# A change to a kernel

A Trainium2 kernel in raw Bass. Each change is traced through the code before it is run; then its result is given, and at the end why.

## The inputs

From the reference program:

~~~python
kernel_name = 'mk_gnn_resnorm_d2_gnn_r32_2594b8'
~~~

The reference program's inputs, by name, type and shape:

~~~text
x: float32 [3125, 16]
src: int32 [103125]
dst: int32 [103125]
edge_attr_13: float32 [103125, 13]
L0_gnn_W1: float32 [16, 16]
L0_gnn_b1: float32 [16]
L0_gnn_W2: float32 [16, 16]
L0_gnn_b2: float32 [16]
L1_gnn_fnet_w1: float32 [13, 32]
L1_gnn_fnet_b1: float32 [32]
L1_gnn_fnet_w2: float32 [32, 256]
L1_gnn_fnet_b2: float32 [256]
L1_gnn_gru_w_ih: float32 [48, 16]
L1_gnn_gru_w_hh: float32 [48, 16]
L1_gnn_gru_b_ih: float32 [48]
L1_gnn_gru_b_hh: float32 [48]
~~~

## The kernel

This version passes the check below. Parts that the changes do not touch are left out, as marked.

~~~python
import concourse.bass as bass
from concourse import mybir
from contextlib import ExitStack
NODES, FEAT, EDGES, EDGE_FEAT, HIDDEN = 3125, 16, 103125, 13, 32
P = 128
NT = 25
ALL = 816
PADS = ALL * P - EDGES
FAR = NODES + -(-PADS // P)
ECH = 12
ECHUNKS = ALL // ECH
SUB = 3
# ... lines 13 to 15 left out
CH = 14
# ... lines 17 to 21 left out
PE_MAX = CH - min(POOL_T)
POOL_MAX = max(POOL_T)
PAIRS = (PE_MAX + 1) // 2
KEYS, LOWS = 2, 13
EC = PE_MAX * P
WIN = 6
# ... lines 28 to 33 left out
GATES = 3 * FEAT
# ... lines 35 to 37 left out
TW = CH // 2 * QW
# ... lines 39 to 41 left out
GROUP = 8
DEG, GCN1, GCN2, GRU1, GRU2 = range(5)
EARLY = 20
EARLY_CHUNKS = CHUNKS - 5
HALVES = ((0, 2 * GROUP), (2 * GROUP, NT))
def gnn_kernel(nc, x_in, xg_in, src_in, src_flat, dst_in, first_in, edge_t, w1_in, b1_in, gw1_in, gb1_in, gw2_in, gb2_in,
               w2_in, b2_in, w2_pair, b2_pair, fold_in, wih_in, whh_in, bih_in, gate_bias_in, ident_in, iota_in, wide_in, twice_h, twice_l, slot_in, keys_in, out):
    f32, i32, bf16, f16 = mybir.dt.float32, mybir.dt.int32, mybir.dt.bfloat16, mybir.dt.float16
    ALU, ACT, AX = mybir.AluOpType, mybir.ActivationFunctionType, mybir.AxisListType
    ds = bass.ds
    ctx = ExitStack()
    with ctx:
        def sb(name, shape, dt=f32):
            return ctx.enter_context(nc.sbuf_tensor(name, shape, dt))
        def sem(name):
            return ctx.enter_context(nc.semaphore(name))
# ... lines 58 to 60 left out
        def carve(floats, parts=P):
            at = taken[0]
# ... lines 63 to 81 left out
        x1 = carve(NT * FEAT).rearrange("p (t f) -> p t f", f=FEAT)
# ... lines 83 to 94 left out
        rings = sb("rings", [P, 5 * ALL + GROUP * FEAT + P])
        hot_h = [rings[:, s * HOT_H:(s + 1) * HOT_H].bitcast(bf16).rearrange("p (j h e) -> p j h e", h=P, e=2) for s in range(2)]
        hot_l = [rings[:, 2 * HOT_H + s * HOT_L:2 * HOT_H + (s + 1) * HOT_L].bitcast(bf16)
                 .rearrange("p (j m e) -> p j m e", m=LS * WIN, e=2) for s in range(2)]
        dst_f, src_f, l_f, rel_f, base_f = (rings[:, k * ALL:(k + 1) * ALL] for k in range(5))
        gw1_blocks = rings[:, 5 * ALL:5 * ALL + GROUP * FEAT]
        slot_matrix = rings[0:CH + 1, 5 * ALL + GROUP * FEAT:5 * ALL + GROUP * FEAT + P]
        key_f, key_p = rings[:, 0:ALL], rings[:, ALL:2 * ALL]
        whh_blocks = rings[:, ALL:ALL + GROUP * GATES]
        wih_blocks = rings[:, ALL + GROUP * GATES:ALL + 2 * GROUP * GATES]
        assert 2 * GROUP * GATES <= ALL
        at = 2 * ALL
        low_f = rings[:, at:at + ALL // 2].bitcast(bf16)
        key_f16 = rings[:, at + ALL // 2:at + ALL].bitcast(f16)
        at += ALL
        x0, z = (rings[:, at + k * NT * FEAT:at + (k + 1) * NT * FEAT].rearrange("p (t f) -> p t f", f=FEAT) for k in range(2))
# ... lines 111 to 120 stand in the diff
        key_ln = sb("key_ln", [P, ALL], bf16)
        rel = sb("rel", [P, ALL], bf16)
        carry_key = sb("carry_key", [P, SUBS], bf16)
        edges_sb = [sb(f"edges_sb{s}", [MLP_ROWS, 2 * P]) for s in range(2)]
        w1_blocks = sb("w1_blocks", [MLP_ROWS, MLP_T * HIDDEN])
# ... lines 126 to 132 stand in the diff
        gw2_blocks = sb("gw2_blocks", [P, GROUP * FEAT])
        gb = [sb("gb1", [P, FEAT]), sb("gb2", [P, FEAT])]
        bih = sb("bih", [P, GATES])
# ... lines 136 to 148 left out
        dinv = sb("dinv", [P, NT, 1])
# ... lines 150 to 156 left out
        psum = [ctx.enter_context(nc.psum_tensor(f"psum{i}", [128, 1024], f32)) for i in range(4)]
        bank = [psum[i // 2][:, (i % 2) * 512:(i % 2) * 512 + 512] for i in range(8)]
        adj_sum = [bank[u][:, 0:LS * W].rearrange("p (l n) -> p l n", n=W) for u in range(PER)]
        mlp_bank, base_bank, xw_bank, count_bank = bank[4:6], bank[4:6], bank[6], bank[7]
        sum_bank, slot_bank, place_bank, pick_bank = bank[0], bank[2], bank[3], bank[4:8] + bank[1:2]
# ... lines 162 to 178 left out
        fast_step = sem("fast_step")
# ... lines 180 to 188 left out
        hidden_stored = [sem(f"hidden_stored{s}") for s in range(2)]
        xw_done = sem("xw_done")
        x0_in = sem("x0_in")
        flat_in = sem("flat_in")
        whh_in_place = sem("whh_in_place")
# ... lines 194 to 196 left out
        parts_ready = sem("parts_ready")
        gcn_parts_ready = sem("gcn_parts_ready")
# ... lines 199 to 204 stand in the diff
        gates_kept = sem("gates_kept")
        gather_turn = sem("gather_turn")
        load_turn = sem("load_turn")
        gathered = [[sem(f"gathered{g}_{s}") for s in range(4)] for g in range(2)]
# ... lines 209 to 242 left out
        table_half = sem("table_half")
        table_ready = sem("table_ready")
        table_stored = sem("table_stored")
# ... lines 246 to 256 left out
        out_ready = sem("out_ready")
        out_stored = sem("out_stored")
        N_CONSTS = 17
        SORTED = "the general path is taken unless the nodes of every sub-chunk lie in order and within its columns"
# ... lines 261 to 267 stand in the diff
                step(c, c % 2, c % 4, c // 4 + 1)
            with nc.Fori(0, CHUNKS // 4 - 2, engines=[eng.engine], hint_back_edge=True) as i:
# ... lines 270 to 273 left out
        def steps_of_two(eng, step):
            for c in range(2):
                step(c, c, 1)
            with nc.Fori(0, ECHUNKS // 2 - 2, engines=[eng.engine], hint_back_edge=True) as i:
                for k in range(2, 4):
                    step(i * 2 + k, k % 2, i + 2)
            for c in range(ECHUNKS - 2, ECHUNKS):
# ... lines 281 to 292 left out
        def _(sp):
# ... lines 294 to 296 left out
            loads = [(ident[:, :], ident_in), (iota[:, :], iota_in), (iota_h[:, :], twice_h), (iota_l[:, :], twice_l),
                     (slot_matrix, slot_in), (turned[:, :], xg_in), (gw1_blocks, gw1_in), (keys[:, :], keys_in),
# ... lines 299 to 303 left out
            for to, what in loads:
                sp.dma_start(to, what).then_inc(consts_in, 16)
# ... lines 306 to 311 left out
            def store_hidden(c, s):
                sp.wait_ge(hidden_ready, c + 1)
                sp.sem_inc(load_turn, 1)
                sp.dma_start(hidden_dram[:, ds(c * EW, EW)], fresh[s]).then_inc(hidden_stored[s], 16)
# ... lines 316 to 325 left out
            store_hidden(ECHUNKS - 1, 1)
            def load_keys(g, c, r):
# ... lines 328 to 331 left out
                sp.dma_start(key_row[r][:, 0:w], keys_flat[:, ds(c * (CH * P) + POOL_T[r] * P, w)].to_broadcast([P, w])
# ... lines 333 to 338 left out
            def turn_nodes(g, t0, t1, done):
                for t in range(t0, t1):
                    at = t % GROUP * FEAT
                    sp.dma_start(turned[at:at + FEAT, t // GROUP * P:(t // GROUP + 1) * P], acc[:, t * P:(t + 1) * P]).then_inc(done, 16)
            for k in range(GCN1, GRU2 + 1):
                g = k - GRU1
                if k == GRU1:
                    with sp.If(general < 1):
                        sp.wait_ge(gcn_done, 2 * len(GCN_BANKS))
                        for c in range(2):
                            load_keys(0, c, c)
# ... lines 350 to 355 stand in the diff
                    sp.dma_start(x0.rearrange("p t f -> p (t f)"), x_in).then_inc(x0_in, 16)
                    with sp.If(general < 1):
# ... lines 358 to 361 left out
                        sp.wait_ge(keys_stored, 16)
                    sp.nop()
# ... lines 364 to 371 stand in the diff
                            if within(c, 2):
                                load_keys(g, c + 2, (r + 2) % 4)
# ... lines 374 to 392 left out
                    sp.nop()
                    sp.wait_ge(node_free, g + 1)
                    turn_nodes(g, EARLY, NT, late_turned)
            sp.wait_ge(table_stored, 64)
            for h, (t0, t1) in enumerate(HALVES):
                sp.wait_ge(out_ready, h + 1)
                sp.dma_start(out[:, t0 * FEAT:t1 * FEAT], z[:, t0:t1, :].rearrange("p t f -> p (t f)")).then_inc(out_stored, 16)
            sp.wait_ge(out_stored, 16 * len(HALVES))
        @block.gpsimd
        def _(pool):
            pool.wait_ge(flag_ready, 1)
            general = pool.value_load(flag_i[0:1, 0:1], min_val=0, max_val=1)
            for ph in range(GCN1, GRU2 + 1):
                g = ph - GRU1
                pool.wait_ge(table_stored, 16 * ph)
# ... lines 408 to 427 left out
                pool.nop()
        @block.scalar
        def _(act):
            act.wait_ge(flag_ready, 1)
            general = act.value_load(flag_i[0:1, 0:1], min_val=0, max_val=1)
            def keep_adjacency(c, s, m):
                _, first = nc.values_load_multi_w_load_instructions(
                    offs[32:33, ds(c * PER, PER)], engines=[act.engine], min_val=0, max_val=AC - W,
                    skip_runtime_bounds_check_because=SORTED)
                for u in range(PER):
                    act.wait_ge(adj_summed, c * PER + (u + 1))
                    if later(c, 1) or u > 0:
# ... lines 440 to 448 stand in the diff
                if g == 0:
                    act.wait_ge(window_ready, c + 1)
                nc.scalar.activation(window[s], window_all[:, ds(c * SLOTS, SLOTS)], ACT.Copy).then_inc(window_copied, 1)
# ... lines 452 to 454 left out
                nc.scalar.activation(window_shows, window[s], ACT.Copy).then_inc(window_shown, 1)
            def copy_sums(g, c, s):
# ... lines 457 to 459 left out
                nc.scalar.activation(sums_sb[s], sum_bank[:, 0:TW + SLOTS], ACT.Copy).then_inc(sums_copied, 1)
            def copy_msg(g, c, s):
# ... lines 462 to 464 left out
                nc.scalar.activation(msg_sb[s][:, 0:HALF], slot_bank[:, 0:HALF], ACT.Copy).then_inc(msg_copied, 1)
            def copy_slots(g, c, s):
# ... lines 467 to 469 left out
                nc.scalar.activation(slots_sb[s], place_bank[:, 0:FEAT], ACT.Copy).then_inc(slots_copied, 1)
            def make_near_hot(g, c, s, r, n):
# ... lines 472 to 475 left out
                nc.scalar.activation(key_far[0][:, 0:w], key_row[r][:, 0:w], ACT.Abs, bias=keys[:, 0:1], scale=-1.0).then_inc(key_near_made, 1)
# ... lines 477 to 480 left out
                nc.scalar.activation(key_far[1][:, 0:w], key_row[r][:, 0:w], ACT.Abs, bias=keys[:, 1:2], scale=-1.0).then_inc(key_far_made, 1)
            def make_far_hot(g, c, s, r):
                w = (CH - POOL_T[r]) * P
                act.wait_ge(key_far_made, c + (1 + g * CHUNKS))
                nc.scalar.activation(key_hot[s][:, EC:EC + w], key_far[1][:, 0:w], ACT.Relu, bias=ones[:, 0:1], scale=-1.0).then_inc(key_hot_ready, 1)
# ... lines 486 to 491 left out
            for ph in range(DEG, GRU2 + 1):
                g = ph - GRU1
                with act.If(general < 1):
                    if ph == DEG:
                        steps_of_two(act, keep_adjacency)
                    elif ph >= GRU1:
# ... lines 498 to 506 left out
                        def step(c, s, r, n):
# ... lines 508 to 515 left out
                            elif g == 0:
# ... lines 517 to 526 left out
                with act.Else():
                    if ph >= GRU1:
                        keep_turned(2 + g)
                        keep_gates(g)
                        with act.Fori(0, TILES) as t:
                            act.wait_ge(g_transposed, t + (2 + g * TILES))
                            nc.scalar.activation(g_hidden_t, bank[7][0:HIDDEN, 256:256 + P], ACT.Copy).then_inc(g_hidden_ready, 1)
                act.nop()
                if ph == GCN1:
                    keep_turned(1)
                if ph >= GRU1:
                    for h, (t0, t1) in enumerate(HALVES):
                        act.wait_ge(rz_in, 2 * g + h + 1)
                        nc.scalar.activation(gate_i[:, t0:t1, 0:32], gate_i[:, t0:t1, 0:32], ACT.Sigmoid).then_inc(rz_out, 1)
# ... lines 541 to 548 stand in the diff
        def _(dve):
            chained = [0, 0, 0]
            def link(ins):
                chained[0] += 1
                ins.then_inc(v_step, 1)
                dve.wait_ge(v_step, chained[0])
            def link_fast(ins):
                chained[1] += 1
                ins.then_inc(fast_step, 1)
                dve.wait_ge(fast_step, chained[1])
            def link_general(ins):
                chained[2] += 1
                ins.then_inc(general_step, 1)
                dve.wait_ge(general_step, chained[2])
# ... lines 563 to 576 left out
            def over_128(to, what, link):
                link(nc.vector.tensor_scalar(to, what, -63.5, 1.0 / P, ALU.add, ALU.mult))
# ... lines 579 to 585 left out
            half = ALL // 2
# ... lines 587 to 624 left out
            nc.vector.tensor_reduce(stat[:, 0, :], worst[:, :], AX.X, ALU.max).then_inc(flags_sum, 1)
# ... lines 626 to 628 left out
            dve.nop().then_inc(flag_ready, 1)
# ... lines 630 to 652 left out
            def relu_hidden(c, s, m):
                dve.wait_ge(mlp_done, c + 1)
                if later(c, 2):
                    dve.wait_ge(hidden_stored[s], m * 16 - 16)
# ... lines 657 to 663 left out
            def add_placed(g, c, s, first):
# ... lines 665 to 668 left out
                nc.vector.tensor_tensor(nodes, nodes, place_bank[0:FEAT, SPAN:2 * SPAN], ALU.add).then_inc(added, 1)
            def make_lows(c):
                of = low_f[:, ds(c * CH, 2 * CH)].rearrange("p (c j o) -> p c j o", j=CH, o=1)[:, :, CH - PE_MAX:CH, :]
                nc.vector.tensor_tensor(low_hot[:, ds(c * PE_MAX, 2 * PE_MAX), 0:LOWS].rearrange("p (c j) b -> p c j b", c=2),
                                        of.to_broadcast([P, 2, PE_MAX, LOWS]),
                                        iota[:, 0:LOWS].rearrange("p (c o b) -> p c o b", c=1, o=1).to_broadcast([P, 2, PE_MAX, LOWS]),
                                        ALU.is_equal).then_inc(low_ready, 2)
            def make_windows(c):
                of = rel[:, ds(c * CH, 2 * CH)].rearrange("p (j o) -> p j o", o=1)
                nc.vector.tensor_tensor(window_all[:, ds(c * SLOTS, 2 * SLOTS)].rearrange("p (j n) -> p j n", n=WIN), of.to_broadcast([P, 2 * CH, WIN]),
                                        iota[:, 0:WIN].rearrange("p (o n) -> p o n", o=1).to_broadcast([P, 2 * CH, WIN]),
                                        ALU.is_equal).then_inc(window_ready, 2)
            def pick_low(g, c, s, r):
# ... lines 682 to 688 left out
                for j in range(0, mine, 2):
# ... lines 690 to 692 left out
                    nc.vector.tensor_tensor(
                        picked[:, j:j + m, :, :], pick_bank[j // 2][:, 0:m * LOWS * FEAT].rearrange("p (j b f) -> p j f b", j=m, f=FEAT),
                        low.rearrange("p j (o b) -> p j o b", o=1).to_broadcast([P, m, FEAT, LOWS]), ALU.mult
                    ).then_inc(picked_low, pair_count(r, j))
                dve.wait_ge(picked_low, pairs_until(g, c) + PAIRS)
                nc.vector.tensor_reduce(xsrc[r][:, POOL_T[r]:CH, :], picked[:, 0:mine, :, :], AX.X, ALU.add).then_inc(xsrc_ready, 1)
            def split(of, to, left, link):
                link(nc.vector.tensor_copy(to(0), of))
                link(nc.vector.tensor_tensor(left, of, to(0), ALU.subtract))
# ... lines 702 to 708 stand in the diff
                    dve.wait_ge(placed, c + (g * CHUNKS - 1))
                nc.vector.tensor_scalar(place[s], iota[:, 0:SPAN], slot_node[:, ds(c, 1)], None,
                                        ALU.is_equal).then_inc(place_ready, 1)
            def widen(g, c, s, r, n):
# ... lines 713 to 717 left out
                nc.vector.tensor_tensor(
                    xwin[s].rearrange("p (j n i) -> p j n i", n=WIN, i=FEAT),
                    xsrc[r].rearrange("p j (o i) -> p j o i", o=1).to_broadcast([P, CH, WIN, FEAT]),
                    window_shows.rearrange("p (j n o) -> p j n o", n=WIN, o=1).to_broadcast([P, CH, WIN, FEAT]),
# ... lines 722 to 728 stand in the diff
                link(nc.vector.tensor_scalar(mean, mean, 1.0 / FEAT, None, ALU.mult))
                link(nc.vector.tensor_tensor(rows_y, rows_y, mean.to_broadcast([P, n, FEAT]), ALU.subtract))
# ... lines 731 to 740 stand in the diff
                return nc.vector.tensor_tensor(gate_i[:, t0:t1, :], bank[4 + k][:, 0:(t1 - t0) * GATES].rearrange("p (t g) -> p t g", g=GATES),
                                               inv_deg[:, t0:t1, :].to_broadcast([P, t1 - t0, GATES]), ALU.mult)
            def open_gates(t0, t1):
                gates = gate_i[:, t0:t1, :]
                nc.vector.tensor_tensor(gates[:, :, 0:32], gates[:, :, 0:32], gate_h[:, t0:t1, 0:32], ALU.add).then_inc(rz_in, 1)
                link(nc.vector.tensor_tensor(gates[:, :, 32:48], gates[:, :, 32:48], over_nodes(bih[:, 32:48], t1 - t0), ALU.add))
            def new_values(t0, t1, turn):
                new = gate_n[:, t0:t1, 0:16]
                dve.wait_ge(rz_out, turn)
                link(nc.vector.tensor_tensor(new, gate_i[:, t0:t1, 0:16], gate_h[:, t0:t1, 32:48], ALU.mult))
                nc.vector.tensor_tensor(new, new, gate_i[:, t0:t1, 32:48], ALU.add).then_inc(n_in, 1)
            def blend(to, t0, t1, turn):
                rows_y, new = y[:, t0:t1, :], gate_n[:, t0:t1, 0:16]
                dve.wait_ge(n_out, turn)
                link(nc.vector.tensor_tensor(rows_y, table[:, t0:t1, :], new, ALU.subtract))
                link(nc.vector.tensor_tensor(rows_y, rows_y, gate_i[:, t0:t1, 16:32], ALU.mult))
                link(nc.vector.tensor_tensor(to[:, t0:t1, :], rows_y, new, ALU.add))
            def general_tiles(ph):
                g = ph - GRU1
                with dve.Fori(0, TILES) as t:
                    dve.wait_ge(g_blocks, t + (1 + ph * TILES))
                    if ph > DEG:
                        nc.vector.tensor_copy(g_idx, gidx[:, ds(t, 1)]).then_inc(g_idx_ready, 1)
                    for b in range(BLOCKS):
                        last = nc.vector.tensor_scalar(wide[:, b * BLK:(b + 1) * BLK], block_iota, float(b * BLK),
                                                       dst_f[:, ds(t, 1)], ALU.add, ALU.is_equal)
                    last.then_inc(g_wide_ready, 1)
                    if ph > DEG:
                        dve.wait_ge(g_gathered[ph], t * 16 + 16)
                    if ph >= GRU1:
                        dve.wait_ge(g_weights, t + (1 + g * TILES))
                        nc.vector.tensor_tensor(g_prod, bank[7][:, 0:FEAT * FEAT].rearrange("p (i o) -> p i o", o=FEAT),
                                                g_x.rearrange("p (i o) -> p i o", o=1).to_broadcast([P, FEAT, FEAT]),
                                                ALU.mult).then_inc(g_prod_ready, 1)
                        dve.wait_ge(g_prod_ready, t + (2 + g * TILES))
                        nc.vector.tensor_reduce(g_msg, g_prod.rearrange("p i o -> p o i"), AX.X, ALU.add).then_inc(g_msg_ready, 1)
                    dve.wait_ge(g_blocks, t + (2 + ph * TILES))
                    dve.wait_ge(g_added, t + (1 + ph * TILES))
                    for b in range(BLOCKS):
                        part = acc[:, b * BLK:(b + 1) * BLK]
                        last = nc.vector.tensor_tensor(part, part, bank[b][0:FEAT, 0:BLK], ALU.add)
                    last.then_inc(g_added, 1)
                dve.wait_ge(g_added, 1 + (ph + 1) * TILES)
# ... lines 784 to 792 stand in the diff
                    if ph == DEG:
                        steps_of_two(dve, edge_step)
                        relu_hidden(ECHUNKS - 1, 1, ECHUNKS // 2)
                        dve.wait_ge(adj_kept, SUBS)
                        nc.vector.memset(adj[:, :, FAR:AC], 0.0).then_inc(tail_zero, 1)
# ... lines 798 to 804 stand in the diff
                            over_128(key_p, key_f, link_fast)
                            link_fast(nc.vector.scalar_tensor_tensor(key_f, key_p, -float(P), key_f, ALU.mult, ALU.add))
                            link_fast(nc.vector.tensor_scalar(key_p, key_p, float(LOWS), float(P), ALU.is_ge, ALU.mult))
                            nc.vector.tensor_tensor(key_f16, key_f, key_p, ALU.add).then_inc(keys_made, 1)
                            dve.wait_ge(sources_in, 16)
                            link_fast(nc.vector.tensor_copy(key_p, key_p.bitcast(i32)))
                            over_128(key_f, key_p, link_fast)
                            link_fast(nc.vector.tensor_scalar(key_p, key_f, float(LOWS), float(LOWS), ALU.is_ge, ALU.mult))
# ... lines 813 to 821 stand in the diff
                                add_placed(g, c - 3, 1 - s, window_first(c - 3))
                            widen(g, c, s, r, n)
# ... lines 824 to 840 left out
                        link_fast(take_gates(g, 0))
                        add_placed(g, CHUNKS - 2, 0, firsts[1])
                        link_fast(take_gates(g, 1))
                        add_placed(g, CHUNKS - 1, 1, firsts[2])
                        dve.wait_ge(added, (g + 1) * CHUNKS)
                        dve.nop().then_inc(node_free, 1)
# ... lines 847 to 852 stand in the diff
                    dve.nop().then_inc(node_free if ph >= GRU1 else g_node_free, 1)
                    if ph >= GRU1:
                        link_general(take_gates(g, 0))
                        link_general(take_gates(g, 1))
                    if ph == DEG:
                        dve.wait_ge(counted, 1)
                        link_general(nc.vector.tensor_copy(count[:, :, :], count_bank[:, 0:NT * FEAT].rearrange("p (t f) -> p t f", f=FEAT)[:, :, 0:1]))
# ... lines 860 to 865 stand in the diff
                    nc.vector.tensor_scalar(var[:, :, :], count[:, :, :], 1.0, None, ALU.add).then_inc(sqrt_in, 1)
                    dve.wait_ge(sqrt_out, 1)
                    link(nc.vector.reciprocal(dinv[:, :, :], var[:, :, :]))
                    link(nc.vector.reciprocal(inv_deg[:, :, :], stat[:, :, :]))
# ... lines 870 to 897 stand in the diff
                    link(take_gates(g, 2))
                    link(take_gates(g, 3))
                    open_gates(*back)
                    if ph == GRU1:
                        dve.wait_ge(table_stored, 16 * ph)
# ... lines 903 to 921 stand in the diff
            pe.wait_ge(dst_ready, 1)
            half = ALL // 2
            for b in range(2):
                last = mm(base_bank[b][:, 0:half], ones[0:1, :], dst_f[0:1, b * half:(b + 1) * half], start=True, stop=True)
            last.then_inc(bases_ready, 1)
            pe.wait_ge(consts_in, 16 * (N_CONSTS + 1))
            mm(xw_bank[:, NT * FEAT:NT * FEAT + CHUNKS], slot_matrix, first_f[:, :], start=True, stop=True)
            def by_groups(to, weights, width):
                for k, (t0, t1) in enumerate(GROUPS):
                    n = (t1 - t0) * FEAT
                    last = mm(to(k, (t1 - t0) * width), turned[0:n, k * P:(k + 1) * P], weights[0:n, 0:(t1 - t0) * width],
                              start=True, stop=True)
                return last
# ... lines 935 to 952 stand in the diff
                for k, (t0, t1) in enumerate(GROUPS):
                    n, w = (t1 - t0) * FEAT, (t1 - t0) * GATES
                    b, c0 = HIDDEN_GATES[k]
                    mm(bank[b][:, c0:c0 + w], ones[0:2, :], gate_bias[:, 0:w], start=True, stop=False)
                    last = mm(bank[b][:, c0:c0 + w], turned[0:n, k * P:(k + 1) * P], whh_blocks[0:n, 0:w], start=False, stop=True)
                last.then_inc(gates_done, 1)
            def node_gates(k):
                t0, t1 = GROUPS[k]
                n, w = (t1 - t0) * FEAT, (t1 - t0) * GATES
                mm(bank[4 + k][:, 0:w], turned[0:n, k * P:(k + 1) * P], wih_blocks[0:n, 0:w], start=True, stop=True).then_inc(node_sums, 1)
            GW = GROUP * FEAT
            by_groups(lambda k, w: xw_bank[:, k * GW:k * GW + w], gw1_blocks, FEAT).then_inc(xw_done, 1)
            pe.wait_ge(flags_sum, 1)
            mm(bank[7][0:1, 256:257], stat[:, 0, :], ones[:, 0:1], start=True, stop=True).then_inc(flags_sum, 1)
# ... lines 967 to 970 left out
            def edge_mlp(c, s, h):
                last = mm(mlp_bank[s][:, h * MLP_T * HIDDEN:(h + 1) * MLP_T * HIDDEN], edges_sb[s][:, h * P:(h + 1) * P],
# ... lines 973 to 981 left out
            def adjacency(c, s, m):
                _, at = nc.values_load_multi_w_load_instructions(
# ... lines 984 to 986 left out
                for u in range(PER):
# ... lines 988 to 995 left out
                    for j in range(SUB):
                        tile = u * SUB + j
                        to = adj_sum[u][:, :, 0:WIN] if j == 0 else adj_sum[u][:, :, ds(at[u * 2 + j - 1], WIN)]
# ... lines 999 to 1003 left out
            def convolve(ph):
                pe.wait_ge(gcn_parts_ready, ph)
                for b, t0, t1 in GCN_BANKS:
                    for t in range(t0, t1):
                        at = (t - t0) * 3 * FEAT
# ... lines 1009 to 1012 left out
            def pick(g, c, s, r):
                pe.wait_ge(key_hot_ready, c + (1 + g * CHUNKS))
                for j in range(CH - POOL_T[r]):
                    if j % 2 == 0 and later(c, 1):
                        pe.wait_ge(picked_low, pairs_until(g, c) + (j // 2 + 1 - PAIRS))
                    at = (j % 2) * LOWS * FEAT
# ... lines 1019 to 1025 left out
            def window_sums(g, c, s, r, n):
# ... lines 1027 to 1040 left out
                for j in range(0, CH, 2):
                    q, at = j // 2 % 4, TW + j * WIN
# ... lines 1043 to 1068 left out
            def place_slots(g, c, s):
# ... lines 1070 to 1073 left out
                mm(place_bank[0:FEAT, SPAN:2 * SPAN], slots_sb[s], place[s], start=True, stop=True).then_inc(placed, 1)
            def general_tiles(ph):
                g = ph - GRU1
                with pe.Fori(0, TILES) as t:
                    if ph >= GRU1:
                        pe.wait_ge(g_prod_ready, t + (1 + g * TILES))
                        pe.wait_ge(g_hidden_in[g], t * 16 + 16)
                        mm(bank[7][0:HIDDEN, 256:256 + P], g_hidden, ident[:, :], start=True, stop=True).then_inc(g_transposed, 1)
                        pe.wait_ge(g_hidden_ready, t + (1 + g * TILES))
                        weights = bank[7][:, 0:FEAT * FEAT]
                        mm(weights, g_hidden_t, w2row, start=True, stop=False).then_inc(g_weights_begun, 1)
                        pe.wait_ge(g_weights_begun, t + (1 + g * TILES))
                        mm(weights, ones[0:1, :], b2row, start=False, stop=True).then_inc(g_weights, 1)
# ... lines 1087 to 1089 left out
                    what = ones[:, 0:FEAT] if ph == DEG else g_x if ph <= GCN2 else g_msg
# ... lines 1091 to 1095 left out
            for ph in range(DEG, GRU2 + 1):
# ... lines 1097 to 1099 left out
                with pe.If(general < 1):
# ... lines 1101 to 1108 left out
                    else:
# ... lines 1110 to 1119 left out
                        pe.wait_ge(parts_ready, g + 1)
# ... lines 1121 to 1134 left out
                with pe.Else():
                    if ph == DEG:
                        steps_of_two(pe, edges_alone)
                        pe.wait_ge(hidden_ready, ECHUNKS)
                    if ph >= GRU1:
# ... lines 1140 to 1142 left out
                    if ph >= GRU1:
# ... lines 1144 to 1146 left out
                    if ph < GRU1:
                        pe.wait_ge(g_node_free, ph + 1)
                        for t in range(NT):
                            last = mm(bank[7][:, t * FEAT:(t + 1) * FEAT], acc[:, t * P:(t + 1) * P], ident[0:FEAT, 0:FEAT],
                                      start=True, stop=True)
# ... lines 1152 to 1161 stand in the diff
                    node_gates(3)
def kernel(**inputs):
# ... lines 1164 to 1168 left out
    def turned(name, shape):
# ... lines 1170 to 1193 left out
    gate_bias = np.concatenate([flat("L1_gnn_gru_b_hh", (1, GATES)), flat("L1_gnn_gru_b_ih", (1, GATES))])
# ... lines 1195 to 1229 left out
~~~

## The check

Each version is built for the chip and then run in the instruction-level simulator with its race detector on. The run must end, and the outputs must be finite and agree with the reference within bounds. A version can fail by a data race, a semaphore race, a deadlock, NaN or inf, wrong values, a read of memory that it has not written, or a refusal by the build. The simulator fills memory that was never written with NaN and refuses most reads of bytes that still belong to an earlier tile.

## Change 1, to the kernel above

~~~diff
--- before.py
+++ after.py
@@ -111,10 +111,9 @@
         at += 2 * NT * FEAT
         table = rings[:, at:at + NT * FEAT].rearrange("p (t f) -> p t f", f=FEAT)
         at += NT * FEAT
-        parts_all = rings[:, at:at + 3 * NT * FEAT // 2].bitcast(bf16)
+        gcn_parts = rings[:, at:at + 3 * NT * FEAT // 2].bitcast(bf16).rearrange("p (t k f) -> p t k f", k=3, f=FEAT)
+        gate_bias = rings[0:2, at:at + GROUP * GATES]
         assert max(at + 3 * NT * FEAT // 2, 2 * (HOT_H + HOT_L)) <= 5 * ALL + GROUP * FEAT + P
-        parts = parts_all.rearrange("p (k t f) -> p k t f", k=3, f=FEAT)
-        gcn_parts = parts_all.rearrange("p (t k f) -> p t k f", k=3, f=FEAT)
         carry = [sb(f"carry{s}", [P, PER, LS], bf16) for s in range(2)]
         gidx = sb("gidx", [P, ALL], i32)
         src_h = sb("src_h", [P, ALL], bf16)
@@ -126,7 +125,7 @@
         fresh_all = sb("fresh", [P, max(2 * EW, ALL)])
         fresh = [fresh_all[:, s * EW:(s + 1) * EW] for s in range(2)]
         dst_i = fresh_all[:, 0:ALL].bitcast(i32)
-        gate_bias = fresh_all[0:2, 0:GROUP * GATES]
+        parts = fresh_all[:, 0:3 * NT * FEAT // 2].bitcast(bf16).rearrange("p (k t f) -> p k t f", k=3, f=FEAT)
         turned = sb("turned", [P, 4 * P])
         y = sb("y", [P, NT, FEAT])
         ident = sb("ident", [P, P])
@@ -199,6 +198,7 @@
         gcn_done = sem("gcn_done")
         to_turn = sem("to_turn")
         turned_done = sem("turned_done")
+        turned_half = sem("turned_half")
         turned_kept = sem("turned_kept")
         weighed = sem("weighed")
         gates_done = sem("gates_done")
@@ -261,7 +261,7 @@
         SLOT_USES = [len(range(r, CHUNKS, 4)) for r in range(4)]
         ROOTS = (DEG, GCN2, GRU2)
         GROUPS = [(g * GROUP, min((g + 1) * GROUP, NT)) for g in range(4)]
-        GCN_BANKS = [(0, 0, 10), (1, 10, 20), (2, 20, NT)]
+        GCN_BANKS = [(0, 0, GROUP), (1, GROUP, 2 * GROUP), (2, 2 * GROUP, NT)]
         HIDDEN_GATES = [(1, 0), (0, 0), (3, 0), (3, GROUP * GATES)]
         def steps(eng, step):
             for c in range(6):
@@ -350,6 +350,7 @@
                         for c in range(2):
                             load_hidden(0, c, c)
                     sp.nop()
+                    sp.dma_start(gate_bias, gate_bias_in).then_inc(whh_in_place, 16)
                 sp.wait_ge(table_ready, k)
                 sp.dma_start(tables[k], table.rearrange("p t f -> p (t f)")).then_inc(table_stored, 16)
                 if k == GCN1:
@@ -364,8 +365,8 @@
                 if k == GCN2:
                     sp.wait_ge(hidden_stored[0], 16 * (ECHUNKS // 2))
                     sp.wait_ge(hidden_stored[1], 16 * (ECHUNKS // 2))
-                    for to, what in ((whh_blocks, whh_in), (wih_blocks, wih_in), (gate_bias, gate_bias_in)):
-                        sp.dma_start(to, what).then_inc(whh_in_place, 16)
+                    sp.dma_start(whh_blocks, whh_in).then_inc(whh_in_place, 16)
+                    sp.dma_start(wih_blocks, wih_in).then_inc(whh_in_place, 16)
                 if k >= GRU1:
                     with sp.If(general < 1):
                         def step(c, s, r, n):
@@ -440,9 +441,11 @@
                         act.wait_ge(adj_kept, c * PER + u)
                     nc.scalar.activation(adj[:, :, ds(first[u], W)], adj_sum[u], ACT.Copy).then_inc(adj_kept, 1)
             def keep_turned(n):
-                act.wait_ge(turned_done, n)
-                nc.scalar.activation(turned[:, 0:3 * P], bank[0][:, 0:3 * P], ACT.Copy)
-                nc.scalar.activation(turned[0:FEAT, 3 * P:4 * P], bank[0][0:FEAT, 3 * P:4 * P], ACT.Copy).then_inc(turned_kept, 1)
+                act.wait_ge(turned_done, 2 * n - 1)
+                nc.scalar.activation(turned[:, 0:2 * P], bank[0][:, 0:2 * P], ACT.Copy).then_inc(turned_half, 1)
+                act.wait_ge(turned_done, 2 * n)
+                nc.scalar.activation(turned[:, 2 * P:3 * P], bank[3][:, 2 * P:3 * P], ACT.Copy)
+                nc.scalar.activation(turned[0:FEAT, 3 * P:4 * P], bank[3][0:FEAT, 3 * P:4 * P], ACT.Copy).then_inc(turned_kept, 1)
             def copy_window(g, c, s):
                 if later(c, 2):
                     act.wait_ge(summed, c + (g * CHUNKS - 1))
@@ -541,8 +544,9 @@
                         act.wait_ge(n_in, 2 * g + h + 1)
                         nc.scalar.activation(gate_n[:, t0:t1, 0:16], gate_n[:, t0:t1, 0:16], ACT.Tanh).then_inc(n_out, 1)
                 if ph in ROOTS:
-                    turn = ROOTS.index(ph)
-                    for h, (t0, t1) in enumerate(HALVES if ph == GRU2 else ((0, NT),)):
+                    turn = {DEG: 0, GCN2: 1, GRU2: 1 + len(GCN_BANKS)}[ph]
+                    pieces = {DEG: ((0, NT),), GCN2: [tiles for b, *tiles in GCN_BANKS], GRU2: HALVES}[ph]
+                    for h, (t0, t1) in enumerate(pieces):
                         act.wait_ge(sqrt_in, turn + h + 1)
                         nc.scalar.activation(var[:, t0:t1, :], var[:, t0:t1, :], ACT.Sqrt).then_inc(sqrt_out, 1)
         @block.vector
@@ -702,7 +706,7 @@
                 link(nc.vector.tensor_copy(to(1), left))
                 link(nc.vector.tensor_tensor(left, left, to(1), ALU.subtract))
                 return nc.vector.tensor_copy(to(2), left)
-            def split_nodes(t0, t1):
+            def split_nodes(t0, t1, link):
                 return split(table[:, t0:t1, :], lambda k: parts[:, k, t0:t1, :], z[:, t0:t1, :], link)
             def make_place(g, c, s):
                 if later(c, 2):
@@ -722,7 +726,7 @@
                     ALU.mult).then_inc(xwin_ready, 1)
             def over_nodes(row, tiles):
                 return row.rearrange("p (o g) -> p o g", o=1).to_broadcast([P, tiles, row.shape[1]])
-            def centre(t0, t1):
+            def centre(t0, t1, link):
                 n = t1 - t0
                 rows_y, mean, spread = y[:, t0:t1, :], stat[:, t0:t1, :], var[:, t0:t1, :]
                 link(nc.vector.tensor_reduce(mean, rows_y, AX.X, ALU.add))
@@ -731,10 +735,28 @@
                 link(nc.vector.tensor_tensor(z[:, t0:t1, :], rows_y, rows_y, ALU.mult))
                 link(nc.vector.tensor_reduce(spread, z[:, t0:t1, :], AX.X, ALU.add))
                 nc.vector.tensor_scalar(spread, spread, 1.0 / FEAT, 1e-5, ALU.mult, ALU.add).then_inc(sqrt_in, 1)
-            def scale(to, t0, t1, turn):
+            def scale(to, t0, t1, turn, link):
                 dve.wait_ge(sqrt_out, turn)
                 link(nc.vector.reciprocal(var[:, t0:t1, :], var[:, t0:t1, :]))
                 return nc.vector.tensor_tensor(to[:, t0:t1, :], y[:, t0:t1, :], var[:, t0:t1, :].to_broadcast([P, t1 - t0, FEAT]), ALU.mult)
+            def convolved(ph, k, link):
+                _, t0, t1 = GCN_BANKS[k]
+                n = t1 - t0
+                rows_y, by_degree = y[:, t0:t1, :], dinv[:, t0:t1, :].to_broadcast([P, n, FEAT])
+                link(nc.vector.tensor_tensor(rows_y, rows_y, table[:, t0:t1, :], ALU.add))
+                link(nc.vector.tensor_tensor(rows_y, rows_y, by_degree, ALU.mult))
+                link(nc.vector.tensor_tensor(rows_y, rows_y, over_nodes(gb[ph - GCN1][:, :], n), ALU.add))
+                if ph == GCN1:
+                    link(nc.vector.tensor_scalar(rows_y, rows_y, 0.0, None, ALU.max))
+                    nc.vector.tensor_tensor(rows_y, rows_y, by_degree, ALU.mult).then_inc(to_turn, 1)
+                else:
+                    dve.wait_ge(x0_in, 16)
+                    link(nc.vector.tensor_tensor(rows_y, rows_y, x0[:, t0:t1, :], ALU.add))
+                    centre(t0, t1, link)
+                    dve.wait_ge(table_stored, 16 * ph)
+                    link(scale(table, t0, t1, 2 + k, link))
+                    if k > 0:
+                        dve.nop().then_inc(table_half if k == 1 else table_ready, 1)
             def take_gates(g, k):
                 t0, t1 = GROUPS[k]
                 dve.wait_ge(node_sums, 4 * g + k + 1)
@@ -784,9 +806,11 @@
             for ph in range(DEG, GRU2 + 1):
                 g = ph - GRU1
                 if ph >= GRU1:
-                    split_nodes(0 if ph == GRU1 else HALVES[1][0], NT).then_inc(parts_ready, 1)
+                    if ph == GRU2:
+                        split_nodes(*HALVES[1], link).then_inc(parts_ready, 1)
                     link(nc.vector.memset(acc, 0.0))
                     if ph == GRU1:
+                        nc.vector.tensor_copy(x1, table)
                         for s in range(2):
                             link(nc.vector.memset(msg_sb[s][:, HALF:P // 2], 0.0))
                 with dve.If(general < 1):
@@ -798,7 +822,15 @@
                         dve.wait_ge(counted, 1)
                         link_fast(nc.vector.tensor_copy(count[:, :, :], count_bank[:, 0:NT].rearrange("p (t o) -> p t o", o=1)))
                     elif ph <= GCN2:
-                        split(table, lambda k: gcn_parts[:, :, k, :], z, link_fast).then_inc(gcn_parts_ready, 1)
+                        if ph == GCN2:
+                            weighed_rows = bank[1][:, 0:NT * FEAT].rearrange("p (t f) -> p t f", f=FEAT)
+                            split(weighed_rows, lambda k: gcn_parts[:, :, k, :], z, link_fast).then_inc(gcn_parts_ready, 1)
+                            link_fast(nc.vector.tensor_copy(table, weighed_rows))
+                            dve.nop().then_inc(table_ready, 1)
+                            dve.wait_ge(hidden_stored[0], 16 * (ECHUNKS // 2))
+                            dve.wait_ge(hidden_stored[1], 16 * (ECHUNKS // 2))
+                        else:
+                            split(table, lambda k: gcn_parts[:, :, k, :], z, link_fast).then_inc(gcn_parts_ready, 1)
                         if ph == GCN1:
                             dve.wait_ge(flat_in, 16)
                             link_fast(nc.vector.tensor_copy(key_f, key_f.bitcast(i32)))
@@ -813,9 +845,13 @@
                             link_fast(nc.vector.tensor_tensor(low_f, key_f, key_p, ALU.subtract))
                         for k, (b, t0, t1) in enumerate(GCN_BANKS):
                             dve.wait_ge(gcn_done, (ph - GCN1) * 3 + k + 1)
-                            last = nc.vector.tensor_reduce(y[:, t0:t1, :], bank[b][:, 0:(t1 - t0) * 3 * FEAT]
-                                                           .rearrange("p (t k f) -> p t f k", k=3, f=FEAT), AX.X, ALU.add)
-                        link_fast(last)
+                            link_fast(nc.vector.tensor_reduce(y[:, t0:t1, :], bank[b][:, 0:(t1 - t0) * 3 * FEAT]
+                                                              .rearrange("p (t k f) -> p t f k", k=3, f=FEAT), AX.X, ALU.add))
+                            convolved(ph, k, link_fast)
+                            if ph == GCN2:
+                                last = split_nodes(t0, t1, link_fast)
+                                if k == 2:
+                                    last.then_inc(parts_ready, 1)
                     else:
                         def step(c, s, r, n):
                             if later(c, 3):
@@ -847,6 +883,9 @@
                 with dve.Else():
                     if ph == DEG:
                         steps_of_two(dve, relu_hidden)
+                    if ph == GCN2:
+                        link_general(nc.vector.tensor_copy(table, bank[1][:, 0:NT * FEAT].rearrange("p (t f) -> p t f", f=FEAT)))
+                        dve.nop().then_inc(table_ready, 1)
                     if ph < GRU1:
                         link_general(nc.vector.memset(acc, 0.0))
                     general_tiles(ph)
@@ -860,6 +899,8 @@
                     elif ph <= GCN2:
                         dve.wait_ge(counted, ph + 1)
                         link_general(nc.vector.tensor_copy(y[:, :, :], bank[7][:, 0:NT * FEAT].rearrange("p (t f) -> p t f", f=FEAT)))
+                        for k in range(len(GCN_BANKS)):
+                            convolved(ph, k, link_general)
                 link(dve.nop())
                 if ph == DEG:
                     nc.vector.tensor_scalar(stat[:, :, :], count[:, :, :], 1.0, None, ALU.max)
@@ -870,28 +911,10 @@
                     link(nc.vector.tensor_tensor(table, y[:, :, :],
                                                  dinv[:, :, :].to_broadcast([P, NT, FEAT]), ALU.mult))
                     dve.nop().then_inc(table_ready, 1)
-                elif ph <= GCN2:
-                    link(nc.vector.tensor_tensor(y[:, :, :], y[:, :, :], table, ALU.add))
-                    link(nc.vector.tensor_tensor(y[:, :, :], y[:, :, :], dinv[:, :, :].to_broadcast([P, NT, FEAT]), ALU.mult))
-                    link(nc.vector.tensor_tensor(y[:, :, :], y[:, :, :], over_nodes(gb[ph - GCN1][:, :], NT), ALU.add))
-                    if ph == GCN1:
-                        link(nc.vector.tensor_scalar(y[:, :, :], y[:, :, :], 0.0, None, ALU.max))
-                        nc.vector.tensor_tensor(y[:, :, :], y[:, :, :], dinv[:, :, :].to_broadcast([P, NT, FEAT]),
-                                                ALU.mult).then_inc(to_turn, 1)
-                        dve.wait_ge(table_stored, 16 * ph)
-                        dve.wait_ge(weighed, 1)
-                        link(nc.vector.tensor_copy(table, bank[1][:, 0:NT * FEAT].rearrange("p (t f) -> p t f", f=FEAT)))
-                        dve.nop().then_inc(table_ready, 1)
-                    else:
-                        dve.wait_ge(x0_in, 16)
-                        link(nc.vector.tensor_tensor(y[:, :, :], y[:, :, :], x0, ALU.add))
-                        dve.wait_ge(table_stored, 16 * ph)
-                        centre(0, NT)
-                        link(scale(x1, 0, NT, 2))
-                        link(nc.vector.tensor_copy(table, x1))
-                        dve.nop().then_inc(table_half, 1)
-                        dve.nop().then_inc(table_ready, 1)
-                else:
+                elif ph == GCN1:
+                    dve.wait_ge(table_stored, 16 * ph)
+                    dve.wait_ge(weighed, 1)
+                elif ph >= GRU1:
                     front, back = HALVES
                     open_gates(*front)
                     new_values(*front, 2 * g + 1)
@@ -903,19 +926,19 @@
                         blend(table, *front, 2 * g + 1)
                         dve.nop().then_inc(table_half, 1)
                         new_values(*back, 2 * g + 2)
-                        link(split_nodes(*front))
+                        link(split_nodes(*front, link))
                         blend(table, *back, 2 * g + 2)
                         dve.nop().then_inc(table_ready, 1)
                     else:
                         blend(y, *front, 2 * g + 1)
                         new_values(*back, 2 * g + 2)
                         link(nc.vector.tensor_tensor(y[:, 0:front[1], :], y[:, 0:front[1], :], x1[:, 0:front[1], :], ALU.add))
-                        centre(*front)
+                        centre(*front, link)
                         blend(y, *back, 2 * g + 2)
                         link(nc.vector.tensor_tensor(y[:, back[0]:NT, :], y[:, back[0]:NT, :], x1[:, back[0]:NT, :], ALU.add))
-                        centre(*back)
-                        scale(z, *front, 3).then_inc(out_ready, 1)
-                        scale(z, *back, 4).then_inc(out_ready, 1)
+                        centre(*back, link)
+                        scale(z, *front, 2 + len(GCN_BANKS), link).then_inc(out_ready, 1)
+                        scale(z, *back, 3 + len(GCN_BANKS), link).then_inc(out_ready, 1)
         @block.tensor
         def _(pe):
             mm = nc.tensor.matmul
@@ -935,18 +958,19 @@
             def turn_group(of, k):
                 t0, t1 = GROUPS[k]
                 n = (t1 - t0) * FEAT
-                return mm(bank[0][0:n, k * P:(k + 1) * P], of[:, t0:t1, :], ident[:, :], start=True, stop=True)
-            def turn_groups(of):
-                for k in range(4):
-                    last = turn_group(of, k)
-                last.then_inc(turned_done, 1)
+                return mm(bank[k // 2 * 3][0:n, k * P:(k + 1) * P], of[:, t0:t1, :], ident[:, :], start=True, stop=True)
+            def turn_half(of, half):
+                turn_group(of, half * 2)
+                turn_group(of, half * 2 + 1).then_inc(turned_done, 1)
             def turn_table(ph):
                 pe.wait_ge(table_half, ph - GCN2)
-                for k in range(2):
-                    turn_group(table, k)
+                turn_half(table, 0)
                 pe.wait_ge(table_ready, ph)
-                turn_group(table, 2)
-                turn_group(table, 3).then_inc(turned_done, 1)
+                turn_half(table, 1)
+            def weigh(k):
+                t0, t1 = GROUPS[k]
+                n, w = (t1 - t0) * FEAT, (t1 - t0) * FEAT
+                return mm(bank[1][:, k * GW:k * GW + w], turned[0:n, k * P:(k + 1) * P], gw2_blocks[0:n, 0:w], start=True, stop=True)
             def hidden_gates(g):
                 pe.wait_ge(turned_kept, 2 + g)
                 pe.wait_ge(whh_in_place, 16 * 3)
@@ -1152,10 +1176,16 @@
                         last.then_inc(counted, 1)
                 pe.nop()
                 if ph == GCN1:
-                    pe.wait_ge(to_turn, 1)
-                    turn_groups(y)
+                    pe.wait_ge(to_turn, 2)
+                    turn_half(y, 0)
+                    pe.wait_ge(turned_half, 1)
+                    weigh(0)
+                    weigh(1)
+                    pe.wait_ge(to_turn, 3)
+                    turn_half(y, 1)
                     pe.wait_ge(turned_kept, 1)
-                    by_groups(lambda k, w: bank[1][:, k * GW:k * GW + w], gw2_blocks, FEAT).then_inc(weighed, 1)
+                    weigh(2)
+                    weigh(3).then_inc(weighed, 1)
                 if ph >= GRU1:
                     pe.wait_ge(late_turned, 16 * (NT - EARLY) * (g + 1))
                     node_gates(2)
~~~

### Trace

1. Hunks in order.
   - Views: `gcn_parts` keeps its place in `rings`; `gate_bias` moves from `fresh_all` to `rings[0:2, at:at+384]`; `parts` moves to `fresh_all[:, 0:600]`.
   - Semaphore `turned_half` added.
   - `GCN_BANKS` becomes (0,0,8), (1,8,16), (2,16,25).
   - SP: `gate_bias` is loaded at k == GRU1; `whh_blocks` and `wih_blocks` stay at GCN2.
   - ACT: `keep_turned` works in two halves, from banks 0 and 3. The root steps wait on new `sqrt_in` counts.
   - DVE: `split_nodes`, `centre` and `scale` take `link`; `convolved` is new. `parts_ready` moves to GCN2, and `x1` is copied at GRU1. The fast and general branches copy `table` from `bank[1]` at GCN2. Each GCN bank is finished as it comes, and the old GCN tail is removed.
   - PE: `turn_half` uses banks 0 and 3. `weigh(k)` writes `bank[1]` in pieces.

2. Addresses. `at` runs 1632, 2448, 3248 (after `x0`, `z`), 3648 (after `table`). `gcn_parts` is 3648..4248 and `gate_bias` is 3648..4032, so they overlap. Can the bias load hit live parts? On the fast path SP first does `sp.wait_ge(gcn_done, 2 * len(GCN_BANKS))`, which is 6. All convolve matmuls have then read `gcn_parts`. `whh_in_place` still totals 48. Closed.

3. `parts` in `fresh_all`: the hidden stores read `fresh`. DVE waits for both `hidden_stored` totals before the GCN2 `split_nodes`. On the general path the first write is at the end of GRU1, after `table_stored` 48. SP issues that store after its own `hidden_stored` waits. Closed.

4. Root counts. DEG waits `sqrt_in` 1; GCN2 has turn 1 and waits 2, 3, 4; GRU2 has turn 4 and waits 5, 6. DVE waits `sqrt_out` 1, then `2 + k` = 2, 3, 4, then 5 and 6. They match on both branches, since the general branch also calls `convolved` three times.

5. GCN1 turning. `to_turn` rises to 1, 2, 3. PE waits 2, which covers nodes 0..15, exactly groups 0 and 1. By then DVE has reduced banks 0 and 1, because each `tensor_reduce` is linked before `convolved`. So `turn_half(y, 0)` into bank 0 and `weigh(0)`, `weigh(1)` into bank 1 meet no reader. `turned_half` 1 covers the `turned` columns read. `turn_half(y, 1)` goes to bank 3 while DVE has finished bank 2. `turned_done` becomes 2, and `keep_turned(1)` waits 1 and 2. `keep_turned(2)` waits 3 and 4, `keep_turned(3)` waits 5 and 6; each `turn_table` supplies two. Closed.

6. Bank 3 in later phases: `place_bank` is bank 3. `turn_half(table, 1)` waits `table_ready`, raised after DVE has passed `dve.wait_ge(added, (g + 1) * CHUNKS)`. `hidden_gates` writes bank 3 only after `turned_kept`. Closed.

7. Table order. At the end of GCN1, DVE waits `table_stored` 16 and `weighed` 1. At GCN2 it raises `table_ready` to 2 after the linked copy. SP stores `tables[2]`, and `convolved` waits `table_stored` 32 before `scale(table, ...)`. `table_half` is raised at k = 1 and `table_ready` (3) at k = 2. No cycle: SP's GRU1 block waits `gcn_done` 6, which PE reaches without SP.

8. The read of bank 1 at GCN2. In order DVE issues
   `split(weighed_rows, lambda k: gcn_parts[:, :, k, :], z, link_fast).then_inc(gcn_parts_ready, 1)`
   and then
   `link_fast(nc.vector.tensor_copy(table, weighed_rows))`.
   `weighed_rows` is `bank[1][:, 0:400]`. The first `gcn_parts_ready` is 1 at GCN1; the split here makes it 2. Which PE work does that release?

9. `convolve(2)` begins `pe.wait_ge(gcn_parts_ready, ph)` and walks `for b, t0, t1 in GCN_BANKS`. Banks are 0 (tiles 0..7), 1 (tiles 8..15), 2 (tiles 16..24). DVE reads the same walk back from `bank[b][:, 0:(t1 - t0) * 3 * FEAT]`, so PE writes bank 1 columns 0..383. The `table` copy reads columns 0..399 of bank 1 on all partitions.
   The split's own two reads of bank 1 (`to(0)` copy and subtract) are linked before the increment, so they are safe. The copy into `table` comes after it. Does anything else hold PE until the copy is complete?
   - `fast_step` is waited on by DVE only in the printed lines.
   - `table_ready` 2 is raised after the copy, but PE's printed wait on it is in `turn_table`, for ph >= GRU1.
   - `gcn_done` runs from PE to DVE, the wrong direction.
   - The matmul lines in `convolve` (1009 to 1012) are left out and unchanged. In the old code the bank 1 copy ended before `gcn_parts_ready` 2, so no extra wait was needed there.

10. Timing gives only a likely gap: the tiles of bank 0 come first on PE, and the copy of 400 elements is short. Nothing enforces that gap. The Trainium skill's PSUM page says that engines are unsynchronized on a bank and quadrant, that a TensorE write beside a VectorE access raises PSUM_COLLISION, and that the guard must be a semaphore by bank. A read and a write with no path between them is what a race detector reports. Before the change the copy sat in GCN1 after `weighed`, and `table` was itself the split's source, so the increment covered it.

11. Remaining places. The PSUM source in the split is the only PSUM input of each instruction and the outputs are in SBUF, so the operands are legal. `z` slices in `centre` and `split_nodes` are disjoint per bank, and writes within one slice are linked. The last `split_nodes` copy reads `z` and raises `parts_ready` to 1, matching `pe.wait_ge(parts_ready, g + 1)`; GRU2 raises 2. The copy to `x1` precedes linked memsets, and `table` is next written much later. The general branch's bank 1 copy precedes its tiles; the printed lines cannot fully close its order with PE's block sums, but that is not the expected path.

12. Weighing. Counts, deadlock paths and aliases hold. The one open edge is the DVE read of `bank[1]` into `table` after `gcn_parts_ready` has released PE's writes of the same bank. It stands on every schedule of the fast path, although actual overlap is only possible. The forecast is a data race report on bank 1 in GCN2. The remaining doubt is the omitted `convolve` lines and whether the detector requires real overlap.

Verdict before the run: it fails with a data race (chance of passing: 14 in 100).

### Result

The version failed with a data race.

~~~text
PsumBankConflict: PSUM bank conflict (core 0): PE WRITE(psum0) and the earlier DVE READ(psum0) both use PSUM bank 1, partitions 0-31, and nothing orders them: the earlier instruction is DVE instruction #511 and engine PE is only synchronized with DVE instructions through #510.
Prior Instruction I-4430 : DVE TensorCopy out=[dt.float32@rings_set+3248:[[4336, 128], [1, 400]]] in=[dt.float32@psum0_set+512:[[1024, 128], [1, 400]]]  update:S[fast_step]++1
Current Instruction I-8255 :  PE Matmult out=[dt.float32@psum0_set+512:[[1024, 128], [1, 48]]] in=[dt.bfloat16@rings_set+7296:[[8672, 128], [1, 48]], dt.bfloat16@arena_set+1024:[[83200, 128], [1, 128]]] start_tensor_calc=True stop_tensor_calc=False tile_size=(128, 128) tile_position=(0, 0) 
~~~

## Trying a fix

Steps 8 to 10 found it: DVE #511, I-4430, reads `weighed_rows` into `table` one instruction after the split released PE, whose I-8255 rewrites bank 1; PE knows DVE only through #510. The linked copy must precede the increment, so it moves ahead of the split.

~~~diff
--- before.py
+++ after.py
@@ -825,7 +825,7 @@
                         if ph == GCN2:
                             weighed_rows = bank[1][:, 0:NT * FEAT].rearrange("p (t f) -> p t f", f=FEAT)
-                            split(weighed_rows, lambda k: gcn_parts[:, :, k, :], z, link_fast).then_inc(gcn_parts_ready, 1)
                             link_fast(nc.vector.tensor_copy(table, weighed_rows))
                             dve.nop().then_inc(table_ready, 1)
+                            split(weighed_rows, lambda k: gcn_parts[:, :, k, :], z, link_fast).then_inc(gcn_parts_ready, 1)
                             dve.wait_ge(hidden_stored[0], 16 * (ECHUNKS // 2))
                             dve.wait_ge(hidden_stored[1], 16 * (ECHUNKS // 2))
~~~

Every DVE read of bank 1 by the copy and the split is then complete before `gcn_parts_ready` reaches 2, so `convolve(2)` meets no open reader. Counts stay the same. `table_ready` 2 rises earlier, but SP only stores `table` and loads `whh_blocks` and `wih_blocks`, which the split does not touch; `table_stored` 16 was awaited already. The remaining risk is a second race in left-out lines. Chance of passing: 85 in 100.

The patched version passed the check.

The patched version passes in the simulator; it was not run on a chip. The patch cures the fault: the linked copy now ends before `gcn_parts_ready` can reach 2. It gives up the overlap of that copy with `convolve(2)`, since the split now starts after it. `table_ready` 2 now comes before the split. The message names only the fast path's copy, so the general path's `link_general` copy stays unproven.

## Why change 1 failed

The rule that decides: a semaphore increment does not cover what its engine issues after it, so a PSUM read issued after the increment stays unordered against the engine it releases, unless another wait orders the two. The Trainium skill's PSUM page asks for the guard by bank and quadrant; by it a real overlap gives `PSUM_COLLISION` and mostly wrong read data. Before the change GCN1 copied `bank[1]` through `link`, ahead of the GCN2 split, so the later increment covered that read.

The trace in hindsight. Steps 8 and 9 decided it, and their numbers hold: 8 tiles of 48 columns give 0..383, and the copy reads 0..399.

Step 6 is too broad. The `table_ready` count of 3 that the first `turn_table` waits for is raised in GCN2 by `convolved`, before any wait on `added`. The order still holds there, because `place_slots` has not yet used bank 3, and PE waited for `turned_kept` 1 in GCN1, which covers ACT's earlier reads of bank 3. Step 7's "which PE reaches without SP" is too broad as well: DVE waits for `table_stored` 16 before the GCN2 split, but SP issues that store in an earlier turn of its loop, so there is no cycle. Step 5's "nodes 0..15" are tiles 0..15 of `y`; the order drawn from them holds.

The message settles both doubts of step 12: the omitted `convolve` lines hold no wait that covers the copy, and the report rests on missing order. Step 10's "the copy of 400 elements is short" was an estimate without a sum. Step 11 left the general path's bank 1 copy open; the patched version leaves that line as it was, and its pass does not show that the general path was run.

To carry over. When a read is moved past a semaphore increment, list what the released engine goes on to write (in PSUM every access, by bank and quadrant), and check that each one that meets the moved read is held by another wait until that read is complete.
